# A change to a kernel

A Trainium2 kernel in Tile for eight cores. Each change is traced through the code before it is run; then its result is given, and at the end why.

## The reference

~~~python
import numpy as np
import jax
import jax.numpy as jnp
def _softmax(x, axis=-1):
    return jax.nn.softmax(x, axis=axis)
def _gelu(x):
    return jax.nn.gelu(x, approximate=True)
def _silu(x):
    return jax.nn.silu(x)
def _sigmoid(x):
    return jax.nn.sigmoid(x)
def _layernorm(x, axis=-1, eps=1e-05):
    m = jnp.mean(x, axis=axis, keepdims=True)
    v = jnp.var(x, axis=axis, keepdims=True)
    return (x - m) / jnp.sqrt(v + eps)
def _scatter_add(tgt, idx, src, axis=0):
    return tgt.at[idx].add(src)
def _segment_sum(src, seg, n):
    return jax.ops.segment_sum(src, seg, n)
kernel_name = 'mk_seq_postln_d1_jaxref_r8_422bff'
def setup_float32(seed: int=0):
    np.random.seed(seed)
    _w = jnp.asarray
    def _L0_attn_setup():
        import jax, jax.numpy as jnp
        import numpy as np
        B, T, C, R = (8, 128, 128, 64)
        EPS = 1e-05
        key = jax.random.key(0)
        ks = jax.random.split(key, 8)
        x = jax.random.normal(ks[0], (B, T, C), dtype=jnp.float32)
        W_attn = jax.random.normal(ks[1], (3 * C, C), dtype=jnp.float32) * 0.02
        W_proj = jax.random.normal(ks[2], (C, C), dtype=jnp.float32) * 0.02
        lora_attn_A = jax.random.normal(ks[3], (C, R), dtype=jnp.float32) * 0.02
        lora_attn_B = jax.random.normal(ks[4], (R, 3 * C), dtype=jnp.float32) * 0.02
        lora_proj_A = jax.random.normal(ks[5], (C, R), dtype=jnp.float32) * 0.02
        lora_proj_B = jax.random.normal(ks[6], (R, C), dtype=jnp.float32) * 0.02
        bn_gamma = jnp.ones((3 * C,), dtype=jnp.float32)
        bn_beta = jnp.zeros((3 * C,), dtype=jnp.float32)
        return {'x': x, 'W_attn': W_attn, 'W_proj': W_proj, 'lora_attn_A': lora_attn_A, 'lora_attn_B': lora_attn_B, 'lora_proj_A': lora_proj_A, 'lora_proj_B': lora_proj_B, 'bn_gamma': bn_gamma, 'bn_beta': bn_beta}
    _L0_attn_in = _L0_attn_setup()
    def _L0_ffn_setup():
        import jax, jax.numpy as jnp
        import numpy as np
        B, L, D = (4, 256, 128)
        E, K, S = (8, 2, 2)
        F = 176
        SCALE = 1.0
        INIT = 0.02
        def _swiglu(x, wg, wu, wd):
            return jax.nn.silu(x @ wg) * (x @ wu) @ wd
        key = jax.random.key(0)
        ks = jax.random.split(key, 8)
        return {'hidden_states': jax.random.normal(ks[0], (B, L, D), jnp.float32), 'gate_w': jax.random.normal(ks[1], (D, E), jnp.float32) * INIT, 'exp_gate': jax.random.normal(ks[2], (E, D, F), jnp.float32) * INIT, 'exp_up': jax.random.normal(ks[3], (E, D, F), jnp.float32) * INIT, 'exp_down': jax.random.normal(ks[4], (E, F, D), jnp.float32) * INIT, 'sh_gate': jax.random.normal(ks[5], (S, D, F), jnp.float32) * INIT, 'sh_up': jax.random.normal(ks[6], (S, D, F), jnp.float32) * INIT, 'sh_down': jax.random.normal(ks[7], (S, F, D), jnp.float32) * INIT}
    _L0_ffn_in = _L0_ffn_setup()
    _d = {'L0_attn_x': _L0_attn_in['x'], 'L0_attn_W_attn': _L0_attn_in['W_attn'], 'L0_attn_W_proj': _L0_attn_in['W_proj'], 'L0_attn_lora_attn_A': _L0_attn_in['lora_attn_A'], 'L0_attn_lora_attn_B': _L0_attn_in['lora_attn_B'], 'L0_attn_lora_proj_A': _L0_attn_in['lora_proj_A'], 'L0_attn_lora_proj_B': _L0_attn_in['lora_proj_B'], 'L0_attn_bn_gamma': _L0_attn_in['bn_gamma'], 'L0_attn_bn_beta': _L0_attn_in['bn_beta'], 'L0_ffn_gate_w': _L0_ffn_in['gate_w'], 'L0_ffn_exp_gate': _L0_ffn_in['exp_gate'], 'L0_ffn_exp_up': _L0_ffn_in['exp_up'], 'L0_ffn_exp_down': _L0_ffn_in['exp_down'], 'L0_ffn_sh_gate': _L0_ffn_in['sh_gate'], 'L0_ffn_sh_up': _L0_ffn_in['sh_up'], 'L0_ffn_sh_down': _L0_ffn_in['sh_down']}
    _x0 = _d['L0_attn_x']
    _d['L0_attn_x'] = jax.random.normal(jax.random.fold_in(jax.random.key(0), 1), (4, 512, 128), dtype=_x0.dtype)
    del _x0
    return _d
def reference_float32(L0_attn_x, L0_attn_W_attn, L0_attn_W_proj, L0_attn_lora_attn_A, L0_attn_lora_attn_B, L0_attn_lora_proj_A, L0_attn_lora_proj_B, L0_attn_bn_gamma, L0_attn_bn_beta, L0_ffn_gate_w, L0_ffn_exp_gate, L0_ffn_exp_up, L0_ffn_exp_down, L0_ffn_sh_gate, L0_ffn_sh_up, L0_ffn_sh_down):
    def _L0_attn_ref(x, W_attn, W_proj, lora_attn_A, lora_attn_B, lora_proj_A, lora_proj_B, bn_gamma, bn_beta):
        import jax, jax.numpy as jnp
        import numpy as np
        B, T, C, R = (8, 128, 128, 64)
        EPS = 1e-05
        Bb, Tt, Cc = x.shape
        Wm_attn = W_attn + (lora_attn_A @ lora_attn_B).reshape(W_attn.shape)
        xa = jnp.einsum('btc,dc->btd', x, Wm_attn)
        mean = xa.mean(axis=(0, 1))
        var = xa.var(axis=(0, 1))
        xa = (xa - mean) * jax.lax.rsqrt(var + EPS) * bn_gamma + bn_beta
        q, k, v = jnp.split(xa, 3, axis=-1)
        scale = 1.0 / jnp.sqrt(jnp.asarray(Cc, dtype=x.dtype))
        att = jnp.einsum('btc,bsc->bts', q, k) * scale
        causal = jnp.tril(jnp.ones((Tt, Tt), dtype=bool))
        att = jnp.where(causal[None, :, :], att, -jnp.inf)
        att = jax.nn.softmax(att, axis=-1)
        y = jnp.einsum('bts,bsc->btc', att, v)
        y = jnp.einsum('btc,dc->btd', y, W_proj)
        Wm_proj = W_proj + (lora_proj_A @ lora_proj_B).reshape(W_proj.shape)
        y = jnp.einsum('btc,dc->btd', y, Wm_proj)
        return y
    def _L0_ffn_ref(hidden_states, gate_w, exp_gate, exp_up, exp_down, sh_gate, sh_up, sh_down):
        import jax, jax.numpy as jnp
        import numpy as np
        B, L, D = (4, 256, 128)
        E, K, S = (8, 2, 2)
        F = 176
        SCALE = 1.0
        INIT = 0.02
        def _swiglu(x, wg, wu, wd):
            return jax.nn.silu(x @ wg) * (x @ wu) @ wd
        Bx, Lx, Dx = hidden_states.shape
        x = hidden_states.reshape(-1, Dx)
        T = x.shape[0]
        shared = jnp.zeros_like(x)
        for i in range(sh_gate.shape[0]):
            shared = shared + _swiglu(x, sh_gate[i], sh_up[i], sh_down[i])
        logits = x @ gate_w
        probs = jax.nn.softmax(logits.astype(jnp.float32), axis=-1)
        w, sel = jax.lax.top_k(probs, K)
        w = w / jnp.sum(w, axis=-1, keepdims=True)
        w = w.astype(hidden_states.dtype)
        Wte = jnp.zeros((T, exp_gate.shape[0]), hidden_states.dtype)
        Wte = Wte.at[jnp.arange(T)[:, None], sel].add(w)
        routed = jnp.zeros_like(x)
        for e in range(exp_gate.shape[0]):
            routed = routed + Wte[:, e:e + 1] * _swiglu(x, exp_gate[e], exp_up[e], exp_down[e])
        out = shared + SCALE * routed
        return out.reshape(Bx, Lx, Dx)
    x = L0_attn_x
    x = _layernorm(x + _L0_attn_ref(x, L0_attn_W_attn, L0_attn_W_proj, L0_attn_lora_attn_A, L0_attn_lora_attn_B, L0_attn_lora_proj_A, L0_attn_lora_proj_B, L0_attn_bn_gamma, L0_attn_bn_beta), axis=-1)
    x = _layernorm(x + _L0_ffn_ref(x, L0_ffn_gate_w, L0_ffn_exp_gate, L0_ffn_exp_up, L0_ffn_exp_down, L0_ffn_sh_gate, L0_ffn_sh_up, L0_ffn_sh_down), axis=-1)
    return x
_drawn_inputs = setup_float32
def setup_float32(seed=0):
    import zlib
    import numpy as np
    out = dict(_drawn_inputs(seed))
    spreads = {'L0_attn_bn_gamma': (1.0, 0.6), 'L0_attn_bn_beta': (0.0, 0.8)}
    factors = {'L0_attn_W_attn': 5.357,
     'L0_attn_W_proj': 4.666,
     'L0_attn_lora_attn_A': 8.0,
     'L0_attn_lora_attn_B': 8.0,
     'L0_attn_lora_proj_A': 8.0,
     'L0_attn_lora_proj_B': 8.0,
     'L0_ffn_gate_w': 8.0,
     'L0_ffn_exp_gate': 8.0,
     'L0_ffn_exp_up': 8.0,
     'L0_ffn_exp_down': 8.0,
     'L0_ffn_sh_gate': 5.932,
     'L0_ffn_sh_up': 5.907,
     'L0_ffn_sh_down': 5.878}
    for name, (base, spread) in spreads.items():
        noise = np.random.default_rng([zlib.crc32(name.encode()), seed]).standard_normal(out[name].shape)
        drawn = base * np.exp(spread * noise) if base else spread * noise
        out[name] = jnp.asarray(drawn.astype(out[name].dtype))
    for name, factor in factors.items():
        out[name] = (out[name] * factor).astype(out[name].dtype)
    return out
def setup_inputs():
    return {k: jnp.asarray(v).astype(jnp.bfloat16) for k, v in setup_float32(0).items()}
def reference(**inputs):
    out = reference_float32(**{k: v.astype(jnp.float32) for k, v in inputs.items()})
    return jax.tree.map(lambda v: v.astype(jnp.bfloat16), out)
~~~

## The kernel

This version passes the check below.

~~~python
from contextlib import ExitStack
import ml_dtypes
import numpy as np
import concourse.bass as bass
from concourse import mybir
from concourse.libnrt import (
    PhysicalAddress,
    get_dma_mask_from_physical,
    logical_to_physical_core_id,
)
F32 = mybir.dt.float32
F32R = mybir.dt.float32r
BF16 = mybir.dt.bfloat16
ALU = mybir.AluOpType
ACTF = mybir.ActivationFunctionType
AX = mybir.AxisListType
POOL = mybir.EngineType.Pool
NEG = -1.0e30
EPS = 1e-5
def input_shard_spec():
    return {}
def kernel(tc, ins, outs):
    nc = tc.nc
    P = 128
    N_TOK = 2048
    E = P + 8
    x = ins["L0_attn_x"]
    out = outs[0]
    sc = 1.0 / float(np.sqrt(128.0))
    tri = np.arange(P)
    strict = np.where(tri[None, :] < tri[:, None], 0.0, NEG)
    incl = np.where(tri[None, :] <= tri[:, None], 0.0, NEG)
    mask_tab = nc.inline_tensor(np.stack([strict, incl]).astype(ml_dtypes.bfloat16), name="mask_tab")
    with ExitStack() as ctx:
        cp = ctx.enter_context(tc.tile_pool(name="const", bufs=1))
        wk = ctx.enter_context(tc.tile_pool(name="work", bufs=2))
        ps = ctx.enter_context(tc.tile_pool(name="ps", bufs=8, space=bass.MemoryType.PSUM))
        ctx.enter_context(tc.manual_schedule())
        def psum(shape, dtype=F32):
            return ps.tile(shape, dtype, tag="ps", name="ps")
        def sb(shape, dtype, name):
            return cp.tile(shape, dtype, name=name)
        mm = nc.tensor.matmul
        xs = sb([P, 8, 258], BF16, "xs")
        nc.vector.memset(xs[:, :, 0:1], 1.0)
        nc.vector.memset(xs[:, :, 257:258], 1.0)
        dummy = sb([P, 2], F32, "dummy")
        nc.vector.memset(dummy[:], 0.0)
        nc.scalar.activation(dummy[:, 0:1], dummy[:, 0:1], ACTF.Exp)
        warm = sb([P, 512], BF16, "warm")
        nc.vector.memset(warm[:], 0.0)
        A1 = sb([P, 64], BF16, "A1")
        B1 = sb([64, 384], BF16, "B1")
        W3 = sb([P, 3, P], BF16, "W3")
        xv = x[:, :, :].flatten().rearrange("(p n c) -> p n c", p=P, n=8)
        nc.gpsimd.dma_start(out=B1[:], in_=ins["L0_attn_lora_attn_B"][:, :])
        nc.sync.dma_start(out=A1[:], in_=ins["L0_attn_lora_attn_A"][:, :])
        nc.sync.dma_start(out=W3[:], in_=ins["L0_attn_W_attn"][:, :].rearrange("(i t) c -> i t c", t=3))
        for m in range(0, 8, 2):
            nc.sync.dma_start(out=xs[:, m:m + 2, 1:257], in_=xv[:, m:m + 2, :])
        pid_a = nc.scalar.partition_id()
        bq = pid_a // 2
        hq = pid_a % 2
        xk = sb([P, 2, 2, P], BF16, "xk")
        xb = x[:, :, :].rearrange("b (h p j) c -> b h p j c", h=2, j=2)
        own = xb[bass.ds(bq, 1), :, :, bass.ds(hq, 1), :].rearrange("b h p j c -> p (b h j) c")
        oth = xb[bass.ds(bq, 1), :, :, bass.ds(1 - hq, 1), :].rearrange("b h p j c -> p (b h j) c")
        hold = sb([P, 1], BF16, "hold")
        nc.scalar.copy(hold[:], A1[:, 0:1])
        nc.scalar.dma_start(out=xk[:, :, 0, :], in_=own)
        nc.scalar.dma_start(out=xk[:, :, 1, :], in_=oth)
        mask = sb([P, 4, P], BF16, "mask")
        nc.scalar.dma_start(
            out=mask[:, 3, :], in_=mask_tab[bass.ds(hq, 1), :, :].rearrange("o p s -> p (o s)")
        )
        ident = sb([P, P], BF16, "ident")
        nc.gpsimd.memset(ident[:], 1.0)
        nc.gpsimd.affine_select(
            out=ident[:], in_=ident[:], compare_op=ALU.is_equal, fill=0.0, base=0, pattern=[[-1, P]],
            channel_multiplier=1,
        )
        A2 = sb([P, 64], BF16, "A2")
        B2 = sb([64, P], BF16, "B2")
        Wp = sb([P, P], BF16, "Wp")
        gbr = sb([6, P], BF16, "gbr")
        gw = sb([P, 8], BF16, "gw")
        nc.sync.dma_start(out=gbr[0:3, :], in_=ins["L0_attn_bn_gamma"][:].rearrange("(b j) -> b j", j=P))
        nc.sync.dma_start(out=gbr[3:6, :], in_=ins["L0_attn_bn_beta"][:].rearrange("(b j) -> b j", j=P))
        nc.gpsimd.dma_start(out=gw[:], in_=ins["L0_ffn_gate_w"][:, :])
        nc.gpsimd.dma_start(out=A2[:], in_=ins["L0_attn_lora_proj_A"][:, :])
        nc.gpsimd.dma_start(out=B2[:], in_=ins["L0_attn_lora_proj_B"][:, :])
        nc.gpsimd.dma_start(out=Wp[:], in_=ins["L0_attn_W_proj"][:, :])
        wg = sb([P, 1408 + 384], BF16, "wg")
        wu = sb([P, 1408 + 384], BF16, "wu")
        wd = sb([P, 14, P], BF16, "wd")
        pid_s = nc.sync.partition_id()
        mhalf = sb([P, 2], F32, "mhalf")
        nc.vector.memset(mhalf[:], -0.5)
        epst = sb([P, 1], F32, "epst")
        nc.vector.memset(epst[:], EPS)
        identf = sb([P, P], F32, "identf")
        nc.vector.memset(mask[:, 0:3, :], 0.0)
        nc.vector.memset(wg[:, 1760:1792], 0.0)
        nc.vector.memset(wu[:, 1760:1792], 0.0)
        nc.vector.memset(wd[96:128, 13, :], 0.0)
        nc.vector.tensor_copy(identf[:], ident[:])
        identr = sb([P, P], F32R, "identr")
        nc.vector.tensor_copy(identr[:], ident[:])
        cent = sb([P, E], BF16, "cent")
        nc.vector.tensor_scalar(cent[:, 0:P], ident[:], -1.0 / P, None, ALU.add)
        nc.gpsimd.affine_select(
            out=mask[:, 2, :], in_=mask[:, 2, :], compare_op=ALU.is_ge, fill=NEG, base=0, pattern=[[-1, P]],
            channel_multiplier=1,
        )
        warm_ps = psum([P, 512])
        def keep_warm(n, cols=512):
            for _ in range(n):
                mm(warm_ps[:, 0:cols], lhsT=warm[:, 0:P], rhs=warm[:, 0:cols], start=True, stop=True)
        keep_warm(3)
        keep_warm(1, 256)
        near = [sb([P, 3, 2, P], BF16, f"near{h}") for h in range(2)]
        far = [sb([P, 2, P], BF16, f"far{h}") for h in range(2)]
        cc = ctx.enter_context(
            tc.collective(
                replica_groups=[list(range(8))], shared_outs=[t[:] for t in near + far], sems=4
            )
        )
        m2_ps = psum([P, 130])
        mm(m2_ps[:], lhsT=warm[:, 0:P], rhs=warm[:, 0:130], start=True, stop=False)
        at_ps = psum([64, P], BF16)
        nc.tensor.transpose(at_ps[:], A1[:], ident[:])
        AT = sb([64, P], BF16, "AT")
        nc.vector.tensor_copy(AT[:], at_ps[:])
        wt_ps = psum([P, 384])
        wt3 = wt_ps[:].rearrange("c (i t) -> c t i", t=3)
        for s in range(3):
            mm(wt3[:, s, :], lhsT=W3[:, s, :], rhs=ident[:], start=(s == 0), stop=False)
        for s in range(3):
            mm(wt3[:, s, :], lhsT=B1[:, s * P:(s + 1) * P], rhs=AT[:], start=False, stop=(s == 2))
        WT = sb([P, 384], F32, "WT")
        nc.vector.tensor_copy(WT[:], wt_ps[:])
        WTh = sb([P, 256], BF16, "WTh")
        nc.scalar.copy(WTh[:], WT[:, 0:256])
        WTl = sb([P, 256], BF16, "WTl")
        nc.vector.tensor_sub(WTl[:], WT[:, 0:256], WTh[:])
        gb_ps = psum([P, 6], BF16)
        gb = sb([P, 2, 3], F32, "gb")
        cst = sb([P, 2], F32, "cst")
        gks = sb([P, 1], F32, "gks")
        for m in range(8):
            mm(m2_ps[:, 0:129], lhsT=xs[:, m, 1:129], rhs=xs[:, m, 0:129], start=False, stop=False)
            mm(m2_ps[:, 1:130], lhsT=xs[:, m, 129:257], rhs=xs[:, m, 129:258], start=False, stop=(m == 7))
        m2 = sb([P, 129], F32, "m2")
        nc.vector.tensor_scalar(m2[:, 1:129], m2_ps[:, 1:129], 1.0 / N_TOK, None, ALU.mult)
        nc.vector.tensor_scalar(
            m2[:, 0:1], m2_ps[:, 0:1], m2_ps[:, 129:130], 1.0 / N_TOK, ALU.add, ALU.mult
        )
        wm_ps = psum([P, 3, P])
        for b in range(3):
            nc.tensor.transpose(wm_ps[:, b, :], WT[:, b * P:(b + 1) * P], identf[:])
        cg_ps = psum([P, 8])
        mm(cg_ps[:], lhsT=cent[:, 0:P], rhs=gw[:], start=True, stop=True)
        Wqk = sb([P, 2, 129], F32, "Wqk")
        nc.scalar.copy(Wqk[:, :, 1:129], wm_ps[:, 0:2, :])
        Wv = sb([P, 129], F32, "Wv")
        Wm = [Wqk[:, 0, :], Wqk[:, 1, :], Wv[:]]
        nmean = [w[:, 0:1] for w in Wm]
        xt_ps = psum([P, 4, P], BF16)
        for h in range(2):
            for o in range(2):
                nc.tensor.transpose(xt_ps[:, 2 * h + o, :], xk[:, h, o, :], ident[:])
        cg = sb([P, 8], F32, "cg")
        A2f = sb([P, 64], F32, "A2f")
        nc.gpsimd.tensor_copy(A2f[:], A2[:])
        nc.vector.tensor_copy(cg[:], cg_ps[:])
        st_ps = [psum([P, 129]) for _ in range(3)]
        for b in range(2):
            mm(st_ps[b][:], lhsT=WT[:, b * P:(b + 1) * P], rhs=m2[:], start=True, stop=True)
        nc.tensor.transpose(gb_ps[:], gbr[:], ident[0:6, 0:6])
        a2_ps = psum([64, E])
        mm(a2_ps[:, 0:P], lhsT=A2[:], rhs=cent[:, 0:P], start=True, stop=True)
        mm(a2_ps[:, P:E], lhsT=A2f[:], rhs=cg[:], start=True, stop=True)
        mm(st_ps[2][:], lhsT=WT[:, 2 * P:3 * P], rhs=m2[:], start=True, stop=True)
        xkT = sb([P, 2, 2, P], BF16, "xkT")
        nc.scalar.copy(xkT[:].rearrange("c h o p -> c (h o) p"), xt_ps[:])
        nc.scalar.copy(Wv[:, 1:129], wm_ps[:, 2, :])
        A2T = sb([64, E], F32, "A2T")
        B2f = sb([64, P], F32, "B2f")
        pace = sb([P, 1], BF16, "pace")
        nc.scalar.copy(A2T[:], a2_ps[:])
        nc.gpsimd.tensor_copy(pace[:], xk[:, 1, 1, 0:1])
        Wpf = sb([P, P], F32, "Wpf")
        nc.gpsimd.tensor_copy(Wpf[:], Wp[:])
        nc.gpsimd.tensor_copy(B2f[:], B2[:])
        nc.gpsimd.tensor_copy(wg[:, 1408:1409], pace[:])
        cgh = cent[:, P:E]
        cgl = sb([P, 8], BF16, "cgl")
        nc.gpsimd.tensor_copy(cgh, cg[:])
        nc.gpsimd.tensor_sub(cgl[:], cg[:], cgh)
        for w, shn in ((wg, "L0_ffn_sh_gate"), (wu, "L0_ffn_sh_up")):
            nc.sync.dma_start(
                out=w[:, 1408:1760].rearrange("c (s f) -> c s f", s=2),
                in_=ins[shn][:, :, :].rearrange("s c f -> c s f"),
            )
        for w, exn in ((wg, "L0_ffn_exp_gate"), (wu, "L0_ffn_exp_up")):
            nc.sync.dma_start(
                out=w[:, 0:1408].rearrange("c (e f) -> c e f", e=8),
                in_=ins[exn][:, :, :].rearrange("e c f -> c e f"),
            )
        shd = ins["L0_ffn_sh_down"][:, :, :].rearrange("s f d -> (s f) d")
        nc.sync.dma_start(out=wd[:, 11:13, :], in_=shd[0:256, :].rearrange("(k p) d -> p k d", p=P))
        nc.sync.dma_start(out=wd[0:96, 13, :], in_=shd[256:352, :])
        nc.sync.dma_start(
            out=wd[:, 0:11, :],
            in_=ins["L0_ffn_exp_down"][:, :, :].flatten().rearrange("(p k d) -> p k d", p=P, k=11),
        )
        q_ps = psum([P, 2, P])
        mm(q_ps[:], lhsT=WTh[:, 0:P], rhs=xkT[:, :, 0, :], start=True, stop=False)
        mm(q_ps[:], lhsT=WTl[:, 0:P], rhs=xkT[:, :, 0, :], start=False, stop=True)
        k_ps = [psum([P, 2, P]) for _ in range(2)]
        def keys(h):
            mm(k_ps[h][:], lhsT=WTh[:, P:2 * P], rhs=xkT[:, h, :, :], start=True, stop=False)
            mm(k_ps[h][:], lhsT=WTl[:, P:2 * P], rhs=xkT[:, h, :, :], start=False, stop=True)
        keys(0)
        keys(1)
        wpt_ps = psum([P, E])
        mm(wpt_ps[:], lhsT=B2f[:], rhs=A2T[:], start=True, stop=False)
        mm(wpt_ps[:, 0:P], lhsT=Wp[:], rhs=cent[:, 0:P], start=False, stop=False)
        mm(wpt_ps[:, P:E], lhsT=Wpf[:], rhs=cg[:], start=False, stop=True)
        ve3 = sb([P, 3], F32, "ve3")
        var = sb([P, 3], F32, "var")
        rst = sb([P, 3], F32, "rst")
        junk = [sb([P, 129], F32, f"junk{b}") for b in range(3)]
        def variance(b):
            nc.vector.tensor_tensor_reduce(
                out=junk[b][:], in0=st_ps[b][:], in1=Wm[b], scale=1.0, scalar=EPS, op0=ALU.mult,
                op1=ALU.add, accum_out=ve3[:, b:b + 1],
            )
        def first(b):
            nc.vector.tensor_scalar(nmean[b], st_ps[b][:, 0:1], -1.0, None, ALU.mult)
        def rstd(lo, hi):
            nc.gpsimd.tensor_tensor(rst[:, lo:hi], var[:, lo:hi], mhalf[:, 0:hi - lo], ALU.pow)
        first(0)
        variance(0)
        first(1)
        nc.vector.tensor_copy(gb[:].rearrange("p a b -> p (a b)"), gb_ps[:])
        variance(1)
        nc.vector.tensor_scalar(var[:, 0:2], ve3[:, 0:2], EPS, None, ALU.max)
        rstd(0, 2)
        first(2)
        variance(2)
        nc.vector.tensor_scalar(gks[:], gb[:, 0, 1:2], sc, None, ALU.mult)
        nc.vector.tensor_scalar(var[:, 2:3], ve3[:, 2:3], EPS, None, ALU.max)
        rstd(2, 3)
        nc.vector.tensor_mul(cst[:, 0:1], gks[:], gb[:, 0, 0:1])
        nc.vector.tensor_mul(cst[:, 1:2], gks[:], gb[:, 1, 0:1])
        c10 = sb([P, 2], F32, "c10")
        qc = sb([P, 2, P], F32, "qc")
        nc.scalar.activation(qc[:], q_ps[:], ACTF.Identity, bias=nmean[0], scale=1.0)
        WpT = sb([P, E], F32, "WpT")
        kT = sb([P, 2, 2 * P], F32, "kT")
        nc.scalar.copy(kT[:, 0, :], k_ps[0][:].rearrange("c o p -> c (o p)"))
        nc.scalar.copy(kT[:, 1, :], k_ps[1][:].rearrange("c o p -> c (o p)"))
        s0_ps = psum([P, 2, P])
        s1_ps = psum([P, 4, P])
        mm(s0_ps[:], lhsT=ident[:], rhs=mask[:, 2:4, :], start=True, stop=False)
        mm(s1_ps[:], lhsT=ident[:], rhs=mask[:], start=True, stop=False)
        nc.vector.scalar_tensor_tensor(
            out=c10[:, 0:1], in0=rst[:, 0:1], scalar=rst[:, 1:2], in1=cst[:, 0:1], op0=ALU.mult, op1=ALU.mult
        )
        nc.vector.tensor_mul(c10[:, 1:2], rst[:, 1:2], cst[:, 1:2])
        qs = [sb([P, P], F32, "qs0"), sb([P, P], F32, "qs1")]
        nc.vector.tensor_scalar(qs[0][:], qc[:, 0, :], c10[:, 0:1], c10[:, 1:2], ALU.mult, ALU.add)
        nc.scalar.activation(qs[1][:], qc[:, 1, :], ACTF.Identity, bias=c10[:, 1:2], scale=c10[:, 0:1])
        nc.vector.tensor_copy(WpT[:], wpt_ps[:])
        MT = sb([P, E], F32, "MT")
        mt_ps = psum([P, E])
        mm(mt_ps[:], lhsT=Wpf[:], rhs=WpT[:], start=True, stop=True)
        av = sb([P, 2], F32, "av")
        nc.vector.tensor_mul(av[:, 0:1], rst[:, 2:3], gb[:, 0, 2:3])
        aMT = sb([P, E], F32, "aMT")
        bbc = sb([P, P], F32, "bbc")
        nc.vector.tensor_scalar(aMT[:], mt_ps[:], av[:, 0:1], None, ALU.mult)
        nc.scalar.copy(MT[:], mt_ps[:])
        nc.vector.scalar_tensor_tensor(
            out=av[:, 1:2], in0=nmean[2], scalar=av[:, 0:1], in1=gb[:, 1, 2:3], op0=ALU.mult, op1=ALU.add
        )
        mm(s0_ps[:], lhsT=qs[0][:], rhs=kT[:, 0, :], start=False, stop=True)
        g_ps = psum([P, E])
        mm(g_ps[:], lhsT=Wv[:, 1:129], rhs=aMT[:], start=True, stop=True)
        mm(s1_ps[:], lhsT=qs[1][:], rhs=kT[:], start=False, stop=True)
        Gh = sb([P, E], BF16, "Gh")
        Gl = sb([P, E], BF16, "Gl")
        xG = sb([P, 4, E], F32, "xG")
        xres = sb([P, 2, E], F32, "xres")
        nmax = [sb([P, 1], F32, f"nmax{h}") for h in range(2)]
        p_sb = [sb([P, 2 * h + 2, P], F32R, f"p{h}") for h in range(2)]
        lsum = [sb([P, 1], F32, f"lsum{h}") for h in range(2)]
        rl = [sb([P, 1], F32, f"rl{h}") for h in range(2)]
        pT = [sb([P, 2, P], F32, "pT0"), sb([P, 4, P], F32, "pT1")]
        z1 = [sb([P, E], F32, "z10"), sb([P, E], F32, "z11")]
        def flat(t):
            return t[:].rearrange("t a s -> t (a s)")
        def peak(h, s_ps):
            nc.vector.reduce_max(nmax[h][:], flat(s_ps), axis=AX.X, negate=True)
        def soften(h, s_ps):
            nc.scalar.activation(
                p_sb[h][:], s_ps[:], ACTF.Exp, bias=nmax[h][:], scale=1.0, accum_out=lsum[h][:]
            )
        def flip(h, i, copy):
            for a in range(2):
                nc.tensor.transpose(pt_ps[h + i][:, a, :], p_sb[h][:, 2 * i + a, :], identr[:])
            copy(pT[h][:, 2 * i:2 * i + 2, :], pt_ps[h + i][:])
        def mix(h, o_ps, blocks):
            for a in blocks:
                mm(o_ps[:], lhsT=pT[h][:, a, :], rhs=xG[:, a, :], start=(a == 0), stop=(a == 2 * h + 1))
        def residual(h, o_ps):
            nc.vector.scalar_tensor_tensor(
                out=z1[h][:], in0=o_ps[:], scalar=rl[h][:], in1=xres[:, h, :], op0=ALU.mult, op1=ALU.add
            )
        peak(0, s0_ps)
        nc.vector.tensor_copy(bbc[:], av[:, 1:2].to_broadcast([P, P]))
        nc.scalar.copy(Gh[:], g_ps[:])
        soften(0, s0_ps)
        nc.vector.tensor_sub(Gl[:], g_ps[:], Gh[:])
        peak(1, s1_ps)
        pt_ps = [psum([P, 2, P], F32R) for _ in range(3)]
        flip(0, 0, nc.scalar.copy)
        xg_ps = [psum([P, 2, E]) for _ in range(2)]
        for i in range(2):
            for o in range(2):
                for part, g in enumerate((Gh, Gl)):
                    mm(xg_ps[i][:, o, :], lhsT=xkT[:, i, o, :], rhs=g[:], start=(part == 0), stop=(part == 1))
        nc.scalar.copy(xG[:, 0:2, :], xg_ps[0][:])
        nc.vector.tensor_copy(xG[:, 2:4, :], xg_ps[1][:])
        r_ps = [psum([P, E]), None]
        def centred(h):
            mm(r_ps[h][:], lhsT=xkT[:, h, 0, :], rhs=cent[:], start=True, stop=False)
            mm(r_ps[h][:, P:E], lhsT=xkT[:, h, 0, :], rhs=cgl[:], start=False, stop=False)
            mm(r_ps[h][:], lhsT=bbc[:], rhs=MT[:], start=False, stop=True)
        centred(0)
        soften(1, s1_ps)
        o0_ps = psum([P, E])
        mix(0, o0_ps, range(2))
        nc.vector.reciprocal(rl[0][:], lsum[0][:])
        nc.vector.tensor_copy(xres[:, 0, :], r_ps[0][:])
        residual(0, o0_ps)
        flip(1, 0, nc.scalar.copy)
        x1 = [sb([P, P], F32, f"x1{h}") for h in range(2)]
        x1T = [sb([P, P], BF16, f"x1T{h}") for h in range(2)]
        nm = [sb([P, 1], F32, f"nm{h}") for h in range(2)]
        sq = [sb([P, P], F32, f"sq{h}") for h in range(2)]
        ve = [sb([P, 1], F32, f"ve{h}") for h in range(2)]
        rs = [sb([P, 1], F32, f"rs{h}") for h in range(2)]
        m8 = [sb([P, 8], F32, f"m8{h}") for h in range(2)]
        nmr = [sb([P, 1], F32, f"nmr{h}") for h in range(2)]
        th = [sb([P, 8], F32, f"th{h}") for h in range(2)]
        sel = [sb([P, 8], F32, f"sel{h}") for h in range(2)]
        wx = [sb([P, 8, 16], BF16, f"wx{h}") for h in range(2)]
        def power(h):
            nc.vector.tensor_tensor_reduce(
                out=sq[h][:], in0=z1[h][:, 0:P], in1=z1[h][:, 0:P], scale=1.0 / P, scalar=EPS, op0=ALU.mult,
                op1=ALU.add, accum_out=ve[h][:],
            )
        def rsqrt(h):
            nc.gpsimd.tensor_tensor(rs[h][:], ve[h][:], mhalf[:, 0:1], ALU.pow)
        def turn(src):
            t_ps = psum([P, P])
            nc.tensor.transpose(t_ps[:], src[:], identf[:])
            return t_ps
        def normal(h):
            nc.vector.tensor_scalar(x1[h][:], z1[h][:, 0:P], rs[h][:], None, ALU.mult)
        groups = [(11, 3), (0, 4), (4, 3), (7, 3), (10, 1)]
        def project(w, h, gi):
            c0, n = groups[gi]
            dst = psum([P, n, P])
            for k in range(n):
                ch = c0 + k
                if ch < 11:
                    lhsT = w[:, 0:1408].rearrange("c (p k) -> c k p", k=11)[:, ch, :]
                else:
                    lhsT = w[:, 1408 + (ch - 11) * P:1408 + (ch - 10) * P]
                mm(dst[:, k, :], lhsT=lhsT, rhs=x1T[h][:], start=True, stop=True)
            return dst
        def act(h, gi, g_ps):
            n = groups[gi][1]
            sg = wk.tile([P, 4, P], BF16, name="sg", bufs=8)
            nc.scalar.activation(sg[:, 0:n, :], g_ps[:], ACTF.Silu)
            return sg
        def weigh(eng, h, gi, sg, wb):
            c0, n = groups[gi]
            if c0 == 11:
                return sg
            sw = wk.tile([P, 4, P], BF16, name="sw", bufs=8)
            eng.tensor_mul(sw[:, 0:n, :], sg[:, 0:n, :], wb[:].unsqueeze(1).to_broadcast([P, n, P]))
            return sw
        def lift(h, gi, u_ps):
            c0, n = groups[gi]
            us = wk.tile([P, 4, P], BF16, name="us", bufs=8)
            nc.scalar.copy(us[:, 0:n, :], u_ps[:])
            return us
        def gated(h, gi, sw, u):
            n = groups[gi][1]
            hh = wk.tile([P, 4, P], BF16, name="hh", bufs=8)
            nc.vector.tensor_mul(hh[:, 0:n, :], sw[:, 0:n, :], u[:, 0:n, :])
            return hh
        def down(h, gi, hh, y_ps, last):
            c0, n = groups[gi]
            for k in range(n):
                mm(
                    y_ps, lhsT=hh[:, k, :], rhs=wd[:, c0 + k, :], start=False,
                    stop=(last and k == n - 1),
                )
        def send():
            for arm in tc.SwitchCoreId([POOL], n=128):
                r = arm.logical % 8
                base = arm.logical - r
                dst_phys = logical_to_physical_core_id(base, arm.node_id_4)
                if r:
                    pa = PhysicalAddress.from_phys(dst_phys, node_id=arm.node_id_4)
                    for h in range(2):
                        slot = far[h][:, r - 6, :] if r >= 6 else near[h][:, r // 2, r % 2, :]
                        cc.remote_dma(
                            slot, near[h][:, 0, 0, :], remote_sem=cc.sems[2 * h + (r >= 6)],
                            pid=pa.pnc, routing_id=pa.rid,
                            dma_engine_mask=get_dma_mask_from_physical(arm.pa.phys, dst_phys),
                        )
                else:
                    cc.wait_entry_barrier(synchronizes=[])
                    def lanes(ranks):
                        return sum(
                            get_dma_mask_from_physical(
                                logical_to_physical_core_id(base + rr, arm.node_id_4), dst_phys
                            ).bit_count()
                            for rr in ranks
                        )
                    for h in range(2):
                        cc.wait_inc(cc.sems[2 * h], lanes(range(1, 6)), acquire=[near[h][:]])
                        cc.wait_inc(cc.sems[2 * h + 1], lanes(range(6, 8)), acquire=[far[h][:]])
        y2_ps = [psum([P, 256]), psum([P, 256])]
        lgs = [z1[h][:, P:E] for h in range(2)]
        wbs = [y2_ps[h][:, 128:256] for h in range(2)]
        def top2(h):
            nc.vector.max(m8[h][:], lgs[h])
        def midpoint(h):
            nc.gpsimd.tensor_scalar(nm[h][:], m8[h][:, 0:1], m8[h][:, 1:2], -0.5, ALU.add, ALU.mult)
        def shifted(h):
            nc.gpsimd.tensor_mul(nmr[h][:], nm[h][:], rs[h][:])
        def squash(h):
            nc.scalar.activation(th[h][:], lgs[h], ACTF.Tanh, bias=nmr[h][:], scale=rs[h][:])
        def chosen(h):
            nc.vector.tensor_scalar(sel[h][:], lgs[h], m8[h][:, 1:2], 0.5, ALU.is_ge, ALU.mult)
        def weights(h):
            nc.vector.scalar_tensor_tensor(
                out=wx[h][:], in0=th[h][:].unsqueeze(2).to_broadcast([P, 8, 16]), scalar=1.0,
                in1=sel[h][:].unsqueeze(2).to_broadcast([P, 8, 16]), op0=ALU.add, op1=ALU.mult,
            )
        def spread(h):
            mm(wbs[h], lhsT=wx[h][:].rearrange("t e r -> t (e r)"), rhs=ident[:], start=True, stop=True)
        wb = [sb([P, P], BF16, f"wb{h}") for h in range(2)]
        gt, up, sg, us, sw, hh, flipped = {}, {}, {}, {}, {}, {}, {}
        def gate(*i):
            gt[i] = project(wg, *i)
        def rise(*i):
            up[i] = project(wu, *i)
        def silu(*i):
            sg[i] = act(*i, gt[i])
        def carry(*i):
            us[i] = lift(*i, up[i])
        def spin(*i, eng=nc.vector):
            sw[i] = weigh(eng, *i, sg[i], wb[i[0]])
        def join(*i):
            hh[i] = gated(*i, sw.get(i, sg[i]), us.get(i, up[i]))
        def fall(*i, last=False):
            down(*i, hh[i], y2_ps[i[0]][:, 0:P], last)
        def seed(h):
            mm(y2_ps[h][:, 0:P], lhsT=x1T[h][:], rhs=ident[:], start=True, stop=False)
        lst = [sb([P, 6], F32, f"lst{h}") for h in range(2)]
        lmv = [sb([P, 2], F32, f"lmv{h}") for h in range(2)]
        lrs = [sb([P, 1], F32, f"lrs{h}") for h in range(2)]
        def sums(h):
            nc.vector.bn_stats(lst[h][:], y2_ps[h][:, 0:P])
        def moments(h):
            nc.vector.bn_aggr(lmv[h][:], lst[h][:])
        def preload():
            nc.scalar.activation(dummy[:, 1:2], dummy[:, 1:2], ACTF.Sqrt)
        def root(h):
            nc.scalar.activation(lsd[h][:], lmv[h][:, 1:2], ACTF.Sqrt, bias=epst[:], scale=1.0)
        def invert(h):
            nc.vector.reciprocal(lrs[h][:], lsd[h][:])
        lsd = [sb([P, 1], F32, f"lsd{h}") for h in range(2)]
        yc = [sb([P, P], F32, f"yc{h}") for h in range(2)]
        def drop(h, eng):
            if eng is nc.scalar:
                eng.activation(yc[h][:], y2_ps[h][:, 0:P], ACTF.Identity, bias=lmv[h][:, 0:1], scale=-1.0)
            else:
                eng.tensor_scalar(yc[h][:], y2_ps[h][:, 0:P], lmv[h][:, 0:1], -1.0, ALU.subtract, ALU.mult)
        def finish(h):
            nc.vector.tensor_scalar(near[h][:, 0, 0, :], yc[h][:], lrs[h][:], -1.0, ALU.mult, ALU.mult)
        nc.scalar.activation(dummy[:, 1:2], dummy[:, 1:2], ACTF.Silu)
        power(0)
        rsqrt(0)
        flip(1, 1, nc.vector.tensor_copy)
        r_ps[1] = psum([P, E])
        centred(1)
        nc.vector.tensor_copy(xres[:, 1, :], r_ps[1][:])
        nc.vector.reciprocal(rl[1][:], lsum[1][:])
        top2(0)
        midpoint(0)
        shifted(0)
        o1_ps = psum([P, E])
        mix(1, o1_ps, range(4))
        normal(0)
        flipped["x", 0] = turn(x1[0])
        chosen(0)
        residual(1, o1_ps)
        nc.scalar.copy(x1T[0][:], flipped["x", 0][:])
        gate(0, 4)
        squash(0)
        gate(0, 0)
        power(1)
        top2(1)
        gate(0, 1)
        rsqrt(1)
        weights(0)
        gate(0, 2)
        chosen(1)
        spread(0)
        normal(1)
        midpoint(1)
        silu(0, 4)
        nc.vector.tensor_copy(wb[0][:], wbs[0])
        silu(0, 0)
        rise(0, 0)
        silu(0, 1)
        rise(0, 4)
        flipped["x", 1] = turn(x1[1])
        join(0, 0)
        silu(0, 2)
        shifted(1)
        spin(0, 4, eng=nc.gpsimd)
        spin(0, 1)
        nc.scalar.copy(x1T[1][:], flipped["x", 1][:])
        spin(0, 2, eng=nc.gpsimd)
        rise(0, 1)
        squash(1)
        gate(0, 3)
        gate(1, 1)
        join(0, 4)
        weights(1)
        silu(0, 3)
        silu(1, 1)
        gate(1, 3)
        rise(0, 2)
        spread(1)
        spin(0, 3, eng=nc.gpsimd)
        gate(1, 2)
        gate(1, 0)
        join(0, 1)
        nc.scalar.copy(wb[1][:], wbs[1])
        rise(0, 3)
        silu(1, 2)
        join(0, 2)
        rise(1, 1)
        join(0, 3)
        spin(1, 2)
        seed(0)
        rise(1, 0)
        silu(1, 0)
        join(1, 0)
        seed(1)
        silu(1, 3)
        carry(1, 1)
        rise(1, 3)
        fall(0, 0)
        rise(1, 2)
        gate(1, 4)
        fall(0, 3)
        spin(1, 1, eng=nc.gpsimd)
        carry(1, 3)
        fall(0, 2)
        spin(1, 3, eng=nc.gpsimd)
        silu(1, 4)
        fall(0, 4)
        spin(1, 4, eng=nc.gpsimd)
        fall(0, 1, last=True)
        join(1, 2)
        fall(1, 0)
        join(1, 1)
        rise(1, 4)
        join(1, 3)
        sums(0)
        fall(1, 2)
        fall(1, 1)
        preload()
        join(1, 4)
        moments(0)
        fall(1, 3)
        drop(0, nc.vector)
        fall(1, 4, last=True)
        root(0)
        sums(1)
        invert(0)
        moments(1)
        finish(0)
        root(1)
        drop(1, nc.vector)
        invert(1)
        finish(1)
        send()
        ov = out[:, :, :].rearrange("b (h p j) c -> h p b (j c)", h=2, j=2)
        for h in range(2):
            nc.sync.dma_start(
                out=ov[h][:, 0:3, :], in_=near[h][:].rearrange("p b j c -> p b (j c)"), cond=(pid_s == 0)
            )
            nc.scalar.dma_start(
                out=ov[h][:, 3, :], in_=far[h][:].rearrange("p j c -> p (j c)"), cond=(pid_a == 0)
            )
~~~

## The check

Each version is built for the chip and then run in the instruction-level simulator with its race detector on. The run must end, and the outputs must be finite and agree with the reference within bounds. A version can fail by a data race, a semaphore race, a deadlock, NaN or inf, wrong values, a read of memory that it has not written, or a refusal by the build. The simulator fills memory that was never written with NaN and refuses most reads of bytes that still belong to an earlier tile. Tile gives a tile its slot at its first write; tiles of one tag take their slots in the order in which the code first writes them, while other ready work may be reordered; a deadlock over slots is found when the kernel is built.

## Change 1, to the kernel above

~~~diff
--- before.py
+++ after.py
@@ -42,8 +42,8 @@
             return cp.tile(shape, dtype, name=name)
         mm = nc.tensor.matmul
         xs = sb([P, 8, 258], BF16, "xs")
-        nc.vector.memset(xs[:, :, 0:1], 1.0)
-        nc.vector.memset(xs[:, :, 257:258], 1.0)
+        nc.vector.memset(xs[:, :, 0:1], 1.0 / N_TOK)
+        nc.vector.memset(xs[:, :, 257:258], 1.0 / N_TOK)
         dummy = sb([P, 2], F32, "dummy")
         nc.vector.memset(dummy[:], 0.0)
         nc.scalar.activation(dummy[:, 0:1], dummy[:, 0:1], ACTF.Exp)
@@ -150,19 +150,16 @@
         for m in range(8):
             mm(m2_ps[:, 0:129], lhsT=xs[:, m, 1:129], rhs=xs[:, m, 0:129], start=False, stop=False)
             mm(m2_ps[:, 1:130], lhsT=xs[:, m, 129:257], rhs=xs[:, m, 129:258], start=False, stop=(m == 7))
-        m2 = sb([P, 129], F32, "m2")
-        nc.vector.tensor_scalar(m2[:, 1:129], m2_ps[:, 1:129], 1.0 / N_TOK, None, ALU.mult)
-        nc.vector.tensor_scalar(
-            m2[:, 0:1], m2_ps[:, 0:1], m2_ps[:, 129:130], 1.0 / N_TOK, ALU.add, ALU.mult
-        )
+        m2 = sb([P, 130], F32, "m2")
+        nc.vector.tensor_scalar(m2[:], m2_ps[:], 1.0 / N_TOK, None, ALU.mult)
         wm_ps = psum([P, 3, P])
         for b in range(3):
             nc.tensor.transpose(wm_ps[:, b, :], WT[:, b * P:(b + 1) * P], identf[:])
         cg_ps = psum([P, 8])
         mm(cg_ps[:], lhsT=cent[:, 0:P], rhs=gw[:], start=True, stop=True)
-        Wqk = sb([P, 2, 129], F32, "Wqk")
+        Wqk = sb([P, 2, 130], F32, "Wqk")
         nc.scalar.copy(Wqk[:, :, 1:129], wm_ps[:, 0:2, :])
-        Wv = sb([P, 129], F32, "Wv")
+        Wv = sb([P, 130], F32, "Wv")
         Wm = [Wqk[:, 0, :], Wqk[:, 1, :], Wv[:]]
         nmean = [w[:, 0:1] for w in Wm]
         xt_ps = psum([P, 4, P], BF16)
@@ -173,7 +170,7 @@
         A2f = sb([P, 64], F32, "A2f")
         nc.gpsimd.tensor_copy(A2f[:], A2[:])
         nc.vector.tensor_copy(cg[:], cg_ps[:])
-        st_ps = [psum([P, 129]) for _ in range(3)]
+        st_ps = [psum([P, 130]) for _ in range(3)]
         for b in range(2):
             mm(st_ps[b][:], lhsT=WT[:, b * P:(b + 1) * P], rhs=m2[:], start=True, stop=True)
         nc.tensor.transpose(gb_ps[:], gbr[:], ident[0:6, 0:6])
@@ -230,14 +227,16 @@
         ve3 = sb([P, 3], F32, "ve3")
         var = sb([P, 3], F32, "var")
         rst = sb([P, 3], F32, "rst")
-        junk = [sb([P, 129], F32, f"junk{b}") for b in range(3)]
+        junk = [sb([P, 130], F32, f"junk{b}") for b in range(3)]
         def variance(b):
             nc.vector.tensor_tensor_reduce(
                 out=junk[b][:], in0=st_ps[b][:], in1=Wm[b], scale=1.0, scalar=EPS, op0=ALU.mult,
                 op1=ALU.add, accum_out=ve3[:, b:b + 1],
             )
         def first(b):
-            nc.vector.tensor_scalar(nmean[b], st_ps[b][:, 0:1], -1.0, None, ALU.mult)
+            nc.vector.tensor_scalar(
+                Wm[b][:, 0:130:129], st_ps[b][:, 0:1].to_broadcast([P, 2]), st_ps[b][:, 129:130], -1.0, ALU.add, ALU.mult
+            )
         def rstd(lo, hi):
             nc.gpsimd.tensor_tensor(rst[:, lo:hi], var[:, lo:hi], mhalf[:, 0:hi - lo], ALU.pow)
         first(0)
~~~

### Trace

1. The diff, hunk by hunk.
 - Hunk 1: the constant columns 0 and 257 of `xs` go from 1.0 to `1.0 / N_TOK` (BF16, SBUF).
 - Hunk 2: `m2` widens from 129 to 130 columns. Two Vector instructions become one over all 130 columns of `m2_ps`, with factor `1.0 / N_TOK`. `Wqk` and `Wv` widen to 130 columns.
 - Hunk 3: the three `st_ps` tiles (tag "ps") widen to 130 columns.
 - Hunk 4: `junk` widens to 130. `first(b)` now writes columns 0 and 129 of `Wm[b]` from `st_ps[b]` columns 0 and 129.

2. Hunk 1, representation. 1/2048 is 2^-11, a power of two, so BF16 holds it exactly. The memsets cover columns 0 and 257, and the x loads write `xs[:, m:m + 2, 1:257]`, so every byte of `xs` still has a writer. Who reads the constants? Only the `m2_ps` matmuls, through `rhs=xs[:, m, 0:129]` and `rhs=xs[:, m, 129:258]`. No other reader depended on 1.0.

3. The accumulation by hand. At m=0 the first matmul has the 128 channels of one token set as stationary operand and [const, x] as moving operand. Its output columns 0:129 receive [sum x/2048, x^T x]. The second matmul has `lhsT=xs[:, 0, 129:257]` and moving columns 129..257, which are [x, const]. Its output columns 1:130 receive [x^T x, sum x/2048]. m=3 does the same, and m=7 ends the group.
 With E_a and E_b the sums over the two token halves, the end state is: column 0 = E_a/2048, columns 1..128 = the full second moment S, column 129 = E_b/2048. The clearing matmul on `warm` writes all 130 columns with zeros under `start=True`, so accumulation begins from zero.

4. Hunk 2, the evacuation: `nc.vector.tensor_scalar(m2[:], m2_ps[:], 1.0 / N_TOK, None, ALU.mult)`. Does every column end with the scale that it needs? Columns 1..128 become S/2048, which is right. Column 0 becomes (E_a/2048)/2048 and column 129 becomes (E_b/2048)/2048. The old code had E_a + E_b with ones and multiplied by 1/2048 once, giving the mean. Here the constant column has already divided once and the evacuation divides again. The two halves therefore add to mean/2048, not mean. The question remains whether a later line multiplies by 2048.

5. Following the mean. `mm(st_ps[b][:], lhsT=WT[...], rhs=m2[:], ...)` is linear, so `st_ps[b]` columns 0 and 129 hold the projected halves over 2048. `first(b)` computes (st0 + st129) * -1 and (st129 + st129) * -1? The second input needs care: in0 is `st_ps[b][:, 0:1].to_broadcast([P, 2])`, so both elements are st0, and the pointer scalar is st129. Both outputs are -(st0 + st129). This gives -mean/2048 in column 0 and in column 129. No factor of 2048 appears, so `nmean[b]` is 2048 times too small.

6. The variance. `variance(b)` sums st * Wm over 130 columns: the middle gives W S W^T / 2048 = E[xa^2]. The ends give (st0 + st129) * nmean = -(mean/2048)^2. With a correctly scaled mean this would be -mean^2, so the two-column form is algebraically sound. With the present scale the subtraction practically vanishes and `var` is E[xa^2] instead of the variance. That is a relative error of mean^2/var, around 1/2048 for random x over 2048 tokens, which is small.

7. Size of the mean error. Per channel, x is normal over 2048 tokens, so mean(xa) is about 1/sqrt(2048) = 0.022 of the channel's spread. Readers: `qc` takes `bias=nmean[0]`, and `av[:, 1:2]` takes `in0=nmean[2]`. Key means are not applied, since a row constant drops out of softmax. So normalised q and v are each offset by about 0.022 times gamma, where gamma is lognormal with spread 0.6 (rms near 1.4).
 The v offset is the same for all tokens and does not average out over attention. The two projections have gain near 1.05 and, with lora, near 2.5: 0.16*0.16*8 = 0.2 per entry, together with 0.093, times sqrt(128). The offset in z is then about 0.08 against a spread of 2 to 3, a few per cent. BF16 rounding is about 0.4 per cent.

8. Downstream of that. `lgs` feeds `top2`, `chosen` and `weights`. The gate's entries are 0.16, so logits spread by about 1.8, and a few per cent of error moves them by roughly 0.05. Among 2048 tokens, tens or more have second and third logits closer than that. For those the selected expert changes, which is an error of order one after the last layernorm. The kernel's split `Gh`/`Gl` and `cgl` keep routing far more precise than this. The bound itself is not printed, but these deviations are much above rounding.

9. Legality of the new operands. `first` reads PSUM as one tensor input with a PSUM pointer scalar; the Trainium skill's PSUM page limits VectorE to one PSUM tensor input and says pointer scalars do not count. Its output is FP32 in SBUF with step 129 elements, which stays in the 130-wide row (elements 0 and 129). `variance` has in0 in PSUM and in1 in SBUF, both 130 wide. `st_ps` is 520 bytes, within one 2 KiB bank, and the count of "ps" tiles is unchanged.

10. Unwritten bytes. `Wqk` and `Wv` columns 1..128 come from `wm_ps`; columns 0 and 129 are both written by `first(b)`, issued before `variance(b)` for each b, with Tile's dependencies on the tile. `junk` is write-only. `Wv[:, 1:129]` as `lhsT` excludes the new column. `m2` is fully written. SBUF growth is a few words per partition. No new wait or semaphore is involved.

11. Non-finite values. `var` is clamped with `EPS` by `ALU.max` before `pow`, and E[xa^2] is positive, so `rst` stays finite.

12. Forecast: the build and the orderings hold, and no memory fault is found. The one certain fault is the double division by 2048 in columns 0 and 129, which effectively removes the mean from the batch norm of q and v. Outputs should be finite but a few per cent off on every token, with some routing choices changed. The remaining doubt is only the looseness of the bound.

Verdict before the run: it gives wrong values (chance of passing: 9 in 100).

### Result

The version gave wrong values.

~~~text
AssertionError: relative error 8.951094e-02 > 2e-2
assert 0.08951094388126557 < 0.02
~~~

## Trying a fix

Step 4 found it: both `1.0 / N_TOK` memsets pre-divide columns that the evacuation divides again, giving the relative error 8.951094e-02 against 2e-2. The constants must return to 1.0; rescaling only in `first` would leave the end products of `variance` 2048 times too small.

~~~diff
--- before.py
+++ after.py
@@ -43,6 +43,6 @@
         mm = nc.tensor.matmul
         xs = sb([P, 8, 258], BF16, "xs")
-        nc.vector.memset(xs[:, :, 0:1], 1.0 / N_TOK)
-        nc.vector.memset(xs[:, :, 257:258], 1.0 / N_TOK)
+        nc.vector.memset(xs[:, :, 0:1], 1.0)
+        nc.vector.memset(xs[:, :, 257:258], 1.0)
         dummy = sb([P, 2], F32, "dummy")
         nc.vector.memset(dummy[:], 0.0)
~~~

With ones in `xs`, the single evacuation divides all 130 columns once. `first` then writes minus the mean to columns 0 and 129, and the two end products in `variance` sum to minus the squared mean. Shapes, waits and PSUM tile counts stay as in the run that ended with finite values. The remaining risk is a small fault hidden under the large error, such as changed rounding; none shows in the arithmetic. Chance of passing: 95 in 100.

The patched version passed the check.

The run confirms that one division by the token count restores agreement; the patched version was not run on a chip. The patch cures the fault and gives up only the pre-scaled constants, keeping the single evacuation and the 130-column form. "The constants must return to 1.0" is too strong: they could stay if columns 0 and 129 of `m2_ps` were evacuated with factor 1 and columns 1 to 128 with `1.0 / N_TOK`.

## Why change 1 failed

A normalising factor has to reach each column exactly once. This follows from the linearity of the matmuls and from the arithmetic of the evacuation. Before the change, ones in `xs` left raw sums in `m2_ps`, and each of the two evacuating instructions applied the factor once to its own columns.

By the code's arithmetic a chip would produce the same wrong mean.

The trace in hindsight. The forecast was right. Step 4 decided it by following columns 0 and 129 through both factors; step 5 closed the search for a compensating 2048.

Step 6 called the two-column variance algebraically sound at the right scale, and step 10 found the order and the written bytes in place; the patched version, which keeps both, passes.

Steps 7 and 8 estimated the size and the routing changes; the result settles that the error exceeds the bound, not how it divides between q, v, variance and changed expert choices. The doubt in step 12 about a loose bound is settled by the failing result.

To carry over. When a normalising factor is moved into a constant operand, follow each output column to its last reader and count how often the factor is applied, since columns sharing one evacuation may need different scales.
